# A change to a kernel

A Trainium2 kernel in raw Bass. Each change is traced through the code before it is run; then its result is given, and at the end why.

## The inputs

From the reference program:

~~~python
kernel_name = 'mk_macaron_d1_jaxref_r8_7475c8'
~~~

The reference program's inputs, by name, type and shape:

~~~text
L0_attn_x: float32 [2, 512, 256]
L0_attn_Wq: float32 [256, 128]
L0_attn_Wk: float32 [256, 128]
L0_attn_Wkg1: float32 [256, 16]
L0_attn_Wkg2: float32 [16, 128]
L0_attn_bkg2: float32 [128]
L0_attn_Wv: float32 [256, 256]
L0_attn_Wg: float32 [256, 256]
L0_attn_bg: float32 [256]
L0_attn_Wo: float32 [256, 256]
L0_attn_ln1_w: float32 [256]
L0_attn_ln2_w: float32 [256]
L0_attn_W1: float32 [256, 704]
L0_attn_W3: float32 [256, 704]
L0_attn_W2: float32 [704, 256]
L0_ffn_weight: float32 [256, 256]
L0_ffn_bias: float32 [256]
~~~

## The kernel

This version passes the check below. Parts that the changes do not touch are left out, as marked.

~~~python
from collections import Counter
from contextlib import ExitStack
import numpy as np
import concourse.bass as bass
from concourse import mybir
F32 = mybir.dt.float32
BF16 = mybir.dt.bfloat16
F16 = mybir.dt.float16
ALU = mybir.AluOpType
ACT = mybir.ActivationFunctionType
AX = mybir.AxisListType
P = 128
B, L, D = 2, 512, 256
KC = D // P
H = 16
KD = D // 2 // H
HD = D // H
RANK = 16
HID = 704
FULL = HID // P
LAST = HID - FULL * P
OCT = P // H
QMAX = 127.0
OFFSET = 1536.0
ROUND = 12582912.0 + 0x6600
EPS = 1e-5
NORMALIZER = 16.0
KSCALE = float(D // H) ** -0.5
TABLES = {"exp": "natural_log_exp_and_others", "silu": "silu_and_others"}
TILES = B * L // P
UNITS = [(0, 0, 1), (0, 1, 1), (0, 2, 2), (1, 0, 2), (1, 2, 1), (1, 3, 1)]
NU = len(UNITS)
WIDEST = P * max(count for _, _, count in UNITS)
def whole(block):
    return block.bitcast(F16).rearrange("p (n two) -> p n two", two=2)[:, :, 0]
def batch(u):
    return UNITS[u][0]
def count(u):
    return UNITS[u][2]
def width(u):
    return P * UNITS[u][2]
def first_tile(u):
    b, first, _ = UNITS[u]
    return b * (L // P) + first
def tiles_of(u):
    return first_tile(u), first_tile(u) + count(u)
def tiles(u):
    return slice(*tiles_of(u))
def tokens(u):
    return slice(P * first_tile(u), P * first_tile(u) + width(u))
def own(u):
    _, first, _ = UNITS[u]
    return slice(P * first, P * first + width(u))
ORDER = (0, 2, 4, 6, 1, 3, 5, 7)
GROUP = 4
NG = HD // GROUP
JOINED = [(1024 if u else 512) // width(u) for u in range(NU)]
SCANS = [HD // n for n in JOINED]
CONTINUED = [u for u in range(NU) if UNITS[u][1]]
SHARED = {5: 0}
BIG = 4000.0
PAIRS = 3
def stages(text):
    return [tuple(int(w) if w.isdigit() else w for w in stage.split()) for stage in text.split(",")]
STAGES = {
    "sync": stages(
        "x 0, x 1, x 2, wload kg, x 3, wload wv, x 4, wload wkq, x 5, wload wgo, wload w13, wload w2, load 0 0, "
        "load 0 2, load 0 4, load 0 6, load 0 1, load 0 3, load 0 5, load 0 7, load 1 0, load 1 2, load 1 4, load "
        "1 6, load 1 1, load 1 3, load 1 5, load 1 7, load 2 0, load 2 2, load 2 4, load 2 6, load 2 1, load 2 3, "
        "load 2 5, load 2 7, load 3 0, load 3 2, load 3 4, load 3 6, load 3 1, load 3 3, load 3 5, load 3 7, load "
        "4 0, load 4 2, load 4 4, load 4 6, load 4 1, load 4 3, load 4 5, load 4 7, load 5 0, load 5 2, load 5 4, "
        "load 5 6, load 5 1, load 5 3, load 5 5, load 5 7, store 0, store 1, store 2, store 3, store 4, store 5"),
    "gpsimd": stages(
        "bias, xb 0, xb 1, xb 2, xb 3, xs 1 0, nbz, wvc, xs 1 1, xs 1 2, nm 0, xb 4, xs 1 3, xs 1 4, nm 1, decay "
        "0, xb 5, kv 0 0, kv 0 2, kv 0 4, kv 0 6, xs 1 5, kv 0 1, nrs 3, kv 0 3, kv 0 5, nm 2, nm 3, decay 1, kv "
        "0 7, nrs 4, kv 1 0, kv 1 2, kv 1 4, kv 1 6, kv 1 1, kv 1 3, kv 1 5, kv 1 7, nm 4, decay 2, kv 2 0, kv 2 "
        "2, kv 2 4, kv 2 6, mrs 0, nrs 5, kv 2 1, kv 2 3, nm 5, skip 0, kv 2 5, kv 2 7, kv 3 0, kv 3 2, decay 3, "
        "kv 3 4, mrs 1, kv 3 6, kv 3 1, kv 3 3, kv 3 5, kv 3 7, kv 4 0, mrs 2, kv 4 2, kv 4 4, kv 4 6, kv 4 1, kv "
        "4 3, kv 4 5, kv 4 7, decay 4, kv 5 0, kv 5 2, kv 5 4, skip 1, skip 2, kv 5 6, kv 5 1, decay 5, kv 5 3, "
        "kv 5 5, kv 5 7, x2b 0, mrs 3, mrs 4, x2b 1, x2b 2, skip 3, mrs 5, skip 4, skip 5, xs 2 0, xs 2 1, xs 2 "
        "2, x2b 3, x2b 4, xs 2 3, x2b 5, xs 2 4, xs 2 5"),
    "vector": stages(
        "consts, stats 1 0, stats 1 1, wmax, wround, wqT, amax 1 0, amax 1 1, stats 1 2, stats 1 3, vsum, ffn 1 "
        "0, stats 1 4, moments 0, amax 1 2, norm1 0, amax 1 3, ffn 1 1, stats 1 5, moments 1, ffn 1 2, amax 1 4, "
        "norm1 1, moments 2, ffn 1 3, norm1 2, amax 1 5, ffn 1 4, moments 3, scan 0 0, moments 4, scan 0 1, qs 0 "
        "0, qs 0 1, scan 0 2, scan 0 3, qs 0 2, qs 0 3, ffn 1 5, carry 1 0, og 0, scan 1 0, on 0, qs 1 0, carry 1 "
        "1, res 0, scan 1 1, qs 1 1, moments 5, carry 2 0, og 1, scan 2 0, on 1, scan 2 1, res 1, qs 2 0, qs 2 1, "
        "carry 2 1, hid 0 0, hid 0 1, scan 2 2, hid 0 2, scan 2 3, qs 2 2, qs 2 3, x2 0, scan 3 0, stats 2 0, og "
        "2, on 2, qs 3 0, hid 1 0, res 2, scan 3 1, hid 1 1, scan 3 2, qs 3 1, hid 1 2, scan 3 3, qs 3 2, qs 3 3, "
        "carry 4 0, x2 1, hid 2 0, carry 4 1, scan 4 0, og 3, hid 2 1, on 3, hid 2 2, scan 4 1, res 3, carry 5 0, "
        "carry 5 1, qs 4 0, qs 4 1, stats 2 1, scan 5 0, og 4, x2 2, amax 2 0, on 4, stats 2 2, qs 5 0, res 4, "
        "hid 3 0, scan 5 1, hid 3 1, qs 5 1, hid 3 2, amax 2 1, amax 2 2, og 5, on 5, x2 3, res 5, hid 4 0, hid 4 "
        "1, hid 4 2, stats 2 3, x2 4, hid 5 0, hid 5 1, stats 2 4, ffn 2 0, hid 5 2, amax 2 3, amax 2 4, ffn 2 1, "
        "x2 5, stats 2 5, ffn 2 2, amax 2 5, ffn 2 3, ffn 2 4, ffn 2 5"),
    "scalar": stages(
        "cen 1 0, cen 1 1, wround, wdiag, round 1 0, round 1 1, wqT, hws, xqT 1 0, xqT 1 1, cen 1 2, cen 1 3, cen "
        "1 4, gw, nrs 0, round 1 2, xnT 1 0, xqT 1 2, v 0, round 1 3, nrs 1, z 0, xqT 1 3, round 1 4, k 0, xnT 1 "
        "1, cen 1 5, xqT 1 4, nrs 2, k 1, z 1, v 1, a 0, xnT 1 2, table silu, g 0, g 1, g 2, round 1 5, xin 0, "
        "norm1 3, v 2, xqT 1 5, xnT 1 3, table exp, a 1, osq 0, z 2, xin 1, rstd 0, k 2, norm1 4, xin 2, xnT 1 4, "
        "k 3, z 3, sq 0, v 3, a 2, v 4, osq 1, k 4, norm2 0, z 4, rstd 1, table silu, g 3, norm1 5, xnT 2 0, g 4, "
        "silu 0 0, xnT 1 5, sq 1, xin 3, silu 0 1, silu 0 2, xin 4, table exp, a 3, v 5, k 5, norm2 1, z 5, osq "
        "2, xnT 2 1, rstd 2, table silu, silu 1 0, silu 1 1, sq 2, norm2 2, g 5, xnT 2 2, silu 1 2, silu 2 0, "
        "table exp, a 4, osq 3, table silu, silu 2 1, table exp, rstd 3, table silu, silu 2 2, table exp, a 5, "
        "cen 2 0, sq 3, norm2 3, osq 4, xin 5, xnT 2 3, cen 2 1, rstd 4, table silu, silu 3 0, sq 4, cen 2 2, "
        "norm2 4, silu 3 1, silu 3 2, osq 5, xnT 2 4, round 2 0, round 2 1, table exp, rstd 5, sq 5, table silu, "
        "silu 4 0, round 2 2, norm2 5, silu 4 1, silu 4 2, xnT 2 5, cen 2 3, xqT 2 0, xqT 2 1, silu 5 0, silu 5 "
        "1, silu 5 2, cen 2 4, round 2 3, xqT 2 2, round 2 4, cen 2 5, xqT 2 3, xqT 2 4, round 2 5, xqT 2 5"),
    "tensor": stages(
        "warm0 14, wquant, wscale, xqT 1 0, xqT 1 1, ffn 1 0, warm 5, gatew, warm 5, xnT 1 0, ffn 1 1, xqT 1 2, v "
        "0, ffn 1 2, kz 0, xqT 1 3, warm 8, xnT 1 1, ffn 1 3, q 0, xqT 1 4, kz 1, ffn 1 4, v 1, xnT 1 2, g 0, g "
        "1, g 2, v 2, xqT 1 5, xnT 1 3, kz 2, ffn 1 5, sum 0 0, sum 0 1, q 1, var 0, kz 3, wo 0, xnT 1 4, v 3, "
        "sum 1 0, v 4, kz 4, sum 1 1, q 2, g 3, var 1, xnT 2 0, wo 1, g 4, xnT 1 5, up 0 0, up 0 1, up 0 2, v 5, "
        "kz 5, down 0 0, down 0 1, down 0 2, sum 2 0, sum 2 1, q 3, xnT 2 1, var 2, up 1 0, wo 2, up 1 1, g 5, "
        "down 1 0, down 1 1, xnT 2 2, up 1 2, up 2 0, down 1 2, sum 3 0, sum 3 1, q 4, up 2 1, var 3, up 2 2, wo "
        "3, down 2 0, down 2 1, sum 4 0, sum 4 1, q 5, xnT 2 3, down 2 2, var 4, up 3 0, wo 4, up 3 1, up 3 2, "
        "sum 5 0, sum 5 1, xnT 2 4, down 3 0, var 5, down 3 1, down 3 2, wo 5, up 4 0, up 4 1, up 4 2, xnT 2 5, "
        "down 4 0, down 4 1, xqT 2 0, xqT 2 1, down 4 2, up 5 0, up 5 1, ffn 2 0, up 5 2, down 5 0, xqT 2 2, ffn "
        "2 1, down 5 1, down 5 2, ffn 2 2, xqT 2 3, xqT 2 4, ffn 2 3, ffn 2 4, xqT 2 5, ffn 2 5"),
}
ROTATING = (4, 5, 6, 7)
Q_BANK, O_BANK = 2, 3
PARTS = [min(NG, SCANS[u]) for u in range(NU)]
def keys_of(s):
    if s[0] in ("sum", "q", "warm", "warm0"):
        return []
    if s[0] == "wquant":
        return [("wqT", k) for k in range(KC)]
    if s[0] == "wscale":
        return [("ws",)]
    if s[0] == "up":
        return [("upa", *s[1:]), ("upb", *s[1:])]
    if s[0] == "down":
        return [("x2", s[1])]
    return [s]
def bank_plan():
# ... lines 136 to 139 left out
    for at, s in enumerate(STAGES["tensor"]):
        def idle():
            return min((number for number in ROTATING if number not in held), key=used.get)
        if s[0] == "warm":
            plan[("warm", at)] = (idle(), 0, last.get(idle()))
        for key in keys_of(s):
            n += 1
            if key not in plan:
# ... lines 148 to 150 left out
                last[number] = key
                held.add(number)
            left[key] -= 1
            used[plan[key][0]] = n
            if not left[key]:
                held.discard(plan[key][0])
    return plan
PLAN = bank_plan()
def macaron_block(nc, x, w_ffn, small, gate, w_v, w_kq, w_go, w_up, w_down, out):
    ctx = ExitStack()
    with ctx:
        def sb(name, shape, dt=F32):
            return ctx.enter_context(nc.sbuf_tensor(name, shape, dt))
        def sem(name):
            return ctx.enter_context(nc.semaphore(name))
        x_in = sb("x_in", [P, TILES, D])
        x1 = sb("x1", [P, TILES, D])
        xin = sb("xin", [P, TILES, D])
        cen = sb("cen", [P, TILES, D])
        xqT = sb("xqT", [P, KC, B * L], BF16)
        xT = sb("xT", [P, KC, B * L])
        k_sb = sb("k_sb", [P, B * L])
        v_sb = sb("v_sb", [P, 2 * B * L])
        lg = sb("lg", [P, 2, WIDEST])
        rl = sb("rl", [P, 2, WIDEST])
        gs = sb("gs", [P, 2 * B * L])
        gl = sb("gl", [P, 2, WIDEST])
        gl_first = sb("gl_first", [P, 2])
        first = sb("first", [P, 2])
        kv = sb("kv", [P, sum(HD * width(u) for u in range(NU) if u not in SHARED)])
        qs = sb("qs", [P, 2, OCT * WIDEST])
        osq = sb("osq", [P, 2, 2 * WIDEST])
        og = sb("og", [P, 2, 2 * WIDEST])
        sil = sb("sil", [P, 2, 2 * WIDEST])
        hid = sb("hid", [P, 2, FULL * WIDEST])
        hid_last = sb("hid_last", [P, 2, WIDEST])
        wv = sb("wv", [P, KC, D])
        wkq = sb("wkq", [P, 2, KC, P])
        wgo = sb("wgo", [P, 4, D])
        gw = sb("gw", [P, KC, P])
        wup = sb("wup", [P, KC, 2 * HID])
        w2 = sb("w2", [P, FULL + 1, D])
        vsum = sb("vsum", [P, KC * H])
        ident = sb("ident", [P, P])
        ident16 = sb("ident16", [P, P], F16)
        ones = sb("ones", [P, P])
        zeros = sb("zeros", [P, 512], BF16)
        headmean = sb("headmean", [P, P])
        pick = sb("pick", [P, 2, 32])
        w_in = sb("w_in", [P, 2, D])
        wqT = sb("wqT", [P, KC, D], BF16)
        wdiag = sb("wdiag", [P, 2, P])
        half_ws = sb("half_ws", [P, D])
        smalls = sb("smalls", [P, 7 + D])
# ... lines 205 to 209 left out
        half_exp = sb("half_exp", [P, 2, 2])
        stats = sb("stats", [P, TILES, 6])
        mv = sb("mv", [P, 3, TILES, 2])
        var = sb("var", [P, 2, TILES])
        amax = sb("amax", [P, 2, TILES])
        xs = sb("xs", [P, 2, TILES])
        inv = sb("inv", [P, 2, TILES])
        nvar = sb("nvar", [P, 2, TILES])
        nrs = sb("nrs", [P, 2, TILES])
        nm = sb("nm", [P, 2, TILES])
        ssum = sb("ssum", [P, TILES])
        mrs = sb("mrs", [P, TILES])
        decay = ctx.enter_context(nc.psum_tensor("bank_decay", [P, 1024], F32))
        bank = [None, None] + [ctx.enter_context(nc.psum_tensor(f"bank{i}", [P, 512], F32)) for i in range(2, 8)]
# ... lines 224 to 233 left out
        scalar_step = sem("scalar_step")
        pool_step = sem("pool_step")
        matrices_ready = sem("matrices_ready")
        wscale_ready = sem("wscale_ready")
# ... lines 238 to 259 left out
        v_ready = sem("v_ready")
        v_spread = [[sem(f"v_spread{i}_{c}") for c in range(OCT)] for i in range(2)]
        k_ready = sem("k_ready")
        q_ready = sem("q_ready")
# ... lines 264 to 267 left out
        a_ready = sem("a_ready")
        first_ready = sem("first_ready")
        xin_ready = sem("xin_ready")
        g_ready = sem("g_ready")
        kv_ready = sem("kv_ready")
        scanned = sem("scanned")
        carried = sem("carried")
# ... lines 275 to 318 left out
        def to_fill(key):
            number, _, former = PLAN[key]
            if former:
                nc.tensor.wait_ge(*emptied_by(former))
                if former[0] == "kz":
                    nc.tensor.wait_ge(rl_ready, former[1] + 1)
            return bank[number], filled[number]
        def complete(eng, key):
            number, fills, _ = PLAN[key]
            eng.wait_ge(filled[number], fills)
            return bank[number]
        def rows_of(a, u):
            b, first, count = UNITS[u]
            return a[b, first * P:(first + count) * P, :].rearrange("(i p) c -> p i c", p=P)
        def all_of(a, u):
            return a[:, tiles(u), :].rearrange("p i c -> p (i c)")
        def gated(u):
            return gs[:, 2 * tokens(u).start:2 * tokens(u).stop]
        def segments(u):
            base = sum(HD * width(v) for v in range(SHARED.get(u, u)))
            return kv[:, base:base + HD * width(u)].rearrange("p (s n) -> p s n", n=width(u))
        def values(u):
            return v_sb[:, 2 * tokens(u).start:2 * tokens(u).stop]
        def nth_pair(u, c):
            return OCT * u + ORDER.index(c) + 1
        def pair(c):
            at = 2 * ORDER.index(c)
            return slice(at, at + 2)
        def quads(g):
            return slice(GROUP * g, GROUP * g + GROUP)
        def products(u, par):
            return qs[:, par, 0:OCT * width(u)].rearrange("p (s n) -> p s n", n=width(u))
        def scans_before(u):
            return sum(SCANS[:u])
        def halves_before(u):
            return 2 * sum(v < u for v in CONTINUED)
        def queries(u):
            return bank[Q_BANK][:, 0:width(u)]
# ... lines 357 to 363 left out
        def _(sync):
            for s in STAGES["sync"]:
# ... lines 366 to 382 left out
                elif s[0] == "load":
                    _, u, c = s
                    sync.wait_ge(v_ready, u + 1)
                    if u in SHARED and c == ORDER[0]:
                        former = SHARED[u]
                        sync.wait_ge(qs_ready, NG * (former + 1))
                        sync.wait_ge(carried, halves_before(former + 2))
                    if u >= 2:
                        sync.wait_ge(kv_ready, nth_pair(u - 2, c))
                    n = 2 * width(u)
                    src = values(u)[c::OCT, :]
# ... lines 394 to 401 left out
        def _(pool):
# ... lines 403 to 418 left out
            steps = 0
            def step():
                nonlocal steps
                steps += 1
                return steps
            for s in STAGES["gpsimd"]:
                if s[0] == "bias":
                    pool.wait_ge(small_loaded, 16)
                    pool.tensor_scalar(half_bias[:, :], half_bias[:, :], 0.5, 0.0, ALU.mult, ALU.add
                                       ).then_inc(const_step, 1)
                elif s[0] == "nbz":
                    pool.wait_ge(small_loaded, 16)
                    pool.tensor_scalar(nbz[:, :], bz[:, :], -1.0, 0.0, ALU.mult, ALU.add).then_inc(nbz_ready, 1)
                elif s[0] == "wvc":
                    pool.wait_ge(vsum_ready, 1)
                    for k in range(KC):
                        for t in range(2):
                            half = wv[:, k, t * P:t * P + P].rearrange("p (h c) -> p h c", h=H)
                            ins = pool.tensor_tensor(half, half, vsum[:, k * H:k * H + H].unsqueeze(2).broadcast_to([P, H, OCT]),
                                                     ALU.add)
                        ins.then_inc(wv_ready, 1)
                elif s[0] == "xb":
# ... lines 441 to 443 left out
                    pool.tensor_tensor(x1[:, tiles(u), :], x_in[:, tiles(u), :],
                                       half_bias[:, :].unsqueeze(1).broadcast_to([P, count(u), D]), ALU.add
                                       ).then_inc(xb_ready, 1)
                elif s[0] == "xs":
                    _, st, u = s
                    pool.wait_ge(moments_ready[st], u + 1)
                    pool.tensor_scalar(var[:, st - 1, tiles(u)], mv[:, 2 * st - 2, tiles(u), 1], 1.0, EPS, ALU.mult, ALU.add
                                       ).then_inc(pool_step, 1)
                    pool.wait_ge(pool_step, step())
                    pool.tensor_tensor(var[:, st - 1, tiles(u)], var[:, st - 1, tiles(u)], half_exp[:, 0, 0:count(u)], ALU.pow
                                       ).then_inc(pool_step, 1)
                    pool.wait_ge(pool_step, step())
                    pool.wait_ge(amax_ready[st], u + 1)
                    pool.tensor_tensor(xs[:, st - 1, tiles(u)], amax[:, st - 1, tiles(u)], var[:, st - 1, tiles(u)], ALU.mult
                                       ).then_inc(pool_step, 1)
                    pool.wait_ge(pool_step, step())
                    pool.tensor_scalar(xs[:, st - 1, tiles(u)], xs[:, st - 1, tiles(u)], 1.0 / QMAX, 1e-12, ALU.mult, ALU.max
                                       ).then_inc(xs_ready[st], 1)
                elif s[0] == "nrs":
                    u = s[1]
                    pool.wait_ge(nvar_ready, u + 1)
                    pool.tensor_tensor(nrs[:, :, tiles(u)], nvar[:, :, tiles(u)], half_exp[:, :, 0:count(u)], ALU.pow
                                       ).then_inc(nrs_ready[u], 1)
                elif s[0] == "nm":
                    u = s[1]
                    pool.wait_ge(nrs_ready[u], 1)
                    for r in range(2):
                        ins = pool.tensor_tensor(nm[:, r, tiles(u)], mv[:, 1, tiles(u), 0], nrs[:, r, tiles(u)], ALU.mult)
                    ins.then_inc(pool_step, 1)
                    pool.wait_ge(pool_step, step())
                    pool.tensor_scalar(nm[:, :, tiles(u)], nm[:, :, tiles(u)], -1.0, 0.0, ALU.mult, ALU.add
                                       ).then_inc(nm_ready, 1)
                elif s[0] == "kv":
                    _, u, c = s
                    T = width(u)
                    pool.wait_ge(k_ready, u + 1)
                    pool.wait_ge(v_spread[u % 2][c], 16 * (u // 2 + 1))
                    both = segments(u)[:, pair(c), :]
                    pool.tensor_tensor(both, both, k_sb[:, tokens(u)].unsqueeze(1).broadcast_to([P, 2, T]), ALU.mult
                                       ).then_inc(kv_ready, 1)
                elif s[0] == "decay":
                    u = s[1]
                    T = width(u)
                    pool.wait_ge(rl_ready, u + 1)
                    pool.wait_ge(ln_ready, u + 1)
                    if u >= 2:
                        pool.wait_ge(a_ready, u - 1)
                    pool.tensor_tensor(gl_first[:, u % 2:u % 2 + 1], lg[:, u % 2, 0:1], rl[:, u % 2, 0:1], ALU.add)
                    pool.tensor_tensor(gl[:, u % 2, 1:T], lg[:, u % 2, 1:T], rl[:, u % 2, 1:T], ALU.add
                                       ).then_inc(gl_ready, 1)
                elif s[0] == "mrs":
                    u = s[1]
                    pool.wait_ge(ssum_ready, u + 1)
                    pool.tensor_scalar(mrs[:, tiles(u)], ssum[:, tiles(u)], 1.0 / D, EPS, ALU.mult, ALU.add
                                       ).then_inc(pool_step, 1)
                    pool.wait_ge(pool_step, step())
                    pool.tensor_tensor(mrs[:, tiles(u)], mrs[:, tiles(u)], half_exp[:, 0, 0:count(u)], ALU.pow).then_inc(mrs_ready, 1)
                elif s[0] == "skip":
                    u = s[1]
                    pool.wait_ge(res_ready, u + 1)
                    pool.tensor_tensor(x1[:, tiles(u), :], x1[:, tiles(u), :], xin[:, tiles(u), :], ALU.add
                                       ).then_inc(skip_ready, 1)
                elif s[0] == "x2b":
                    u = s[1]
                    pool.wait_ge(x2_ready, u + 1)
                    pool.wait_ge(const_step, 8)
                    pool.tensor_tensor(xin[:, tiles(u), :], x1[:, tiles(u), :],
                                       half_bias[:, :].unsqueeze(1).broadcast_to([P, count(u), D]), ALU.add
                                       ).then_inc(x2b_ready, 1)
        @block.scalar
        def _(act):
# ... lines 515 to 518 left out
            steps = 0
            def step():
                nonlocal steps
                steps += 1
                return steps
            for s in STAGES["scalar"]:
# ... lines 525 to 560 left out
                elif s[0] == "xqT":
                    _, st, u = s
                    T = width(u)
                    pb = complete(act, s)
                    act.activation(xqT[:, :, tokens(u)], pb[:, 0:KC * T].rearrange("p (k n) -> p k n", k=KC),
                                   ACT.Identity, bias=rounder[:, 1:2]).then_inc(xqT_ready[st], 1)
                elif s[0] == "nrs":
                    u = s[1]
                    act.wait_ge(nvar_ready, u + 1)
                    act.activation(nrs[:, :, tiles(u)], nvar[:, :, tiles(u)], ACT.Ln).then_inc(scalar_step, 1)
                    act.wait_ge(scalar_step, step())
                    act.activation(nrs[:, :, tiles(u)], nrs[:, :, tiles(u)], ACT.Exp, scale=-0.5).then_inc(nrs_ready[u], 1)
                elif s[0] == "norm1":
                    u = s[1]
# ... lines 575 to 579 left out
                elif s[0] == "xnT":
                    _, st, u = s
                    T = width(u)
# ... lines 583 to 589 left out
                elif s[0] == "z":
                    u = s[1]
                    T = width(u)
# ... lines 593 to 604 left out
                elif s[0] == "a":
                    u = s[1]
                    T = width(u)
                    act.wait_ge(gl_ready, u + 1)
                    if u in CONTINUED:
                        if u - 2 in CONTINUED:
                            act.wait_ge(carried, halves_before(u - 1))
                        act.activation(first[:, u % 2:u % 2 + 1], gl_first[:, u % 2:u % 2 + 1], ACT.Exp,
                                       scale=-1.0 / NORMALIZER).then_inc(first_ready, 1)
                    if u:
                        act.wait_ge(scanned, scans_before(u))
                    decays = decay[:, 0:JOINED[u] * T].rearrange("p (s n) -> p s n", n=T)
                    act.activation(decays, gl[:, u % 2, 0:T].unsqueeze(1).broadcast_to([P, JOINED[u], T]), ACT.Exp,
                                   scale=-1.0 / NORMALIZER).then_inc(a_ready, 1)
                elif s[0] == "v":
                    u = s[1]
                    T = width(u)
                    pb = complete(act, s)
                    act.activation(values(u), pb[:, 0:2 * T], ACT.Copy).then_inc(v_ready, 1)
                elif s[0] == "k":
                    u = s[1]
                    T = width(u)
# ... lines 627 to 635 left out
                elif s[0] == "g":
                    u = s[1]
                    T = width(u)
# ... lines 639 to 643 left out
                elif s[0] == "osq":
                    u = s[1]
                    T = width(u)
# ... lines 647 to 650 left out
                elif s[0] == "rstd":
                    u = s[1]
                    T = width(u)
# ... lines 654 to 663 left out
                elif s[0] == "mrs":
                    u = s[1]
                    act.wait_ge(ssum_ready, u + 1)
                    act.activation(mrs[:, tiles(u)], ssum[:, tiles(u)], ACT.Ln, scale=1.0 / D, bias=epsc[:, :]
                                   ).then_inc(scalar_step, 1)
                    act.wait_ge(scalar_step, step())
                    act.activation(mrs[:, tiles(u)], mrs[:, tiles(u)], ACT.Exp, scale=-0.5).then_inc(mrs_ready, 1)
                elif s[0] == "norm2":
                    u = s[1]
# ... lines 673 to 676 left out
                elif s[0] == "silu":
                    _, u, n = s
                    T = width(u)
# ... lines 680 to 690 left out
        def _(pe):
            def project(dst, weights, u):
                for k in range(KC):
                    mm = pe.matmul(dst, weights[k], xT[:, k, tokens(u)], start=(k == 0), stop=(k == KC - 1))
                return mm
            for at, s in enumerate(STAGES["tensor"]):
# ... lines 697 to 728 left out
                elif s[0] in ("xqT", "xnT"):
                    kind, st, u = s
                    T = width(u)
# ... lines 732 to 758 left out
                elif s[0] == "kz":
                    u = s[1]
                    T = width(u)
# ... lines 762 to 767 left out
                elif s[0] == "v":
                    u = s[1]
                    T = width(u)
# ... lines 771 to 776 left out
                elif s[0] == "q":
                    u = s[1]
                    T = width(u)
# ... lines 780 to 784 left out
                elif s[0] == "g":
                    u = s[1]
                    T = width(u)
# ... lines 788 to 793 left out
                elif s[0] == "sum":
                    _, u, par = s
                    T = width(u)
# ... lines 797 to 806 left out
                elif s[0] == "var":
                    u = s[1]
                    T = width(u)
# ... lines 810 to 815 left out
                elif s[0] == "wo":
                    u = s[1]
                    T = width(u)
# ... lines 819 to 826 left out
                elif s[0] == "up":
                    _, u, n = s
                    T = width(u)
# ... lines 830 to 840 left out
                elif s[0] == "down":
                    _, u, n = s
                    T = width(u)
# ... lines 844 to 862 left out
        def _(dve):
            steps = 0
            def step():
                nonlocal steps
                steps += 1
                return steps
            def moments(src, which, u, done):
                for i in range(*tiles_of(u)):
                    ins = dve.bn_stats(stats[:, i, :], src[:, i, :])
                ins.then_inc(vector_step, 1)
                dve.wait_ge(vector_step, step())
                for i in range(*tiles_of(u)):
                    ins = dve.bn_aggr(mv[:, which, i, :], stats[:, i, :])
                ins.then_inc(done, 1)
            for s in STAGES["vector"]:
                if s[0] == "consts":
                    dve.memset(zeros[:, :], 0.0).then_inc(zeros_ready, 1)
                    dve.wait_ge(const_step, 6)
                    dve.tensor_reduce(headmean[:, 0:H], ident[:, :].rearrange("p (m h) -> p h m", h=H), AX.X, ALU.add
                                      ).then_inc(vector_step, 1)
                    dve.wait_ge(vector_step, step())
                    dve.tensor_scalar(headmean[:, H:P].rearrange("p (m h) -> p m h", h=H),
                                      headmean[:, 0:H].unsqueeze(1).broadcast_to([P, OCT - 1, H]), 1.0 / HD, None,
                                      ALU.mult).then_inc(vector_step, 1)
                    dve.wait_ge(vector_step, step())
                    dve.tensor_copy(headmean[:, 0:H], headmean[:, H:2 * H]).then_inc(matrices_ready, 1)
                    for par in range(2):
# ... lines 890 to 892 left out
                elif s[0] == "wmax":
                    dve.wait_ge(w_loaded, 16)
                    dve.tensor_reduce(wst[:, 0:2], w_in[:, :, :], AX.X, ALU.max, apply_absolute_value=True
                                      ).then_inc(vector_step, 1)
                    dve.wait_ge(vector_step, step())
                    dve.tensor_scalar(wst[:, 2:4], wst[:, 0:2], 1e-8, 1.0 / QMAX, ALU.max, ALU.mult
                                      ).then_inc(vector_step, 1)
                    dve.wait_ge(vector_step, step())
                    dve.reciprocal(wst[:, 4:6], wst[:, 2:4]).then_inc(wscale_ready, 1)
                elif s[0] == "wround":
# ... lines 903 to 905 left out
                elif s[0] == "wqT":
                    pb = complete(dve, ("wqT", 1))
                    dve.tensor_scalar(wqT[:, 1, :], pb[:, 0:D], -OFFSET, None, ALU.add).then_inc(wqT_ready[1], 1)
                elif s[0] == "vsum":
                    dve.wait_ge(loaded["wv"], 16)
# ... lines 911 to 913 left out
                    ins.then_inc(vector_step, 1)
                    dve.wait_ge(vector_step, step())
                    dve.tensor_scalar(vsum[:, :], vsum[:, :], -1.0 / HD, None, ALU.mult).then_inc(vsum_ready, 1)
                elif s[0] == "stats":
                    _, st, u = s
                    if st == 1:
                        dve.wait_ge(x_loaded[u], 16)
                    else:
                        dve.wait_ge(x2_ready, u + 1)
                    moments(x_in if st == 1 else x1, 2 * st - 2, u, moments_ready[st])
                elif s[0] == "cen":
                    _, st, u = s
                    src = x_in if st == 1 else x1
                    dve.wait_ge(moments_ready[st], u + 1)
                    for i in range(*tiles_of(u)):
                        ins = dve.tensor_scalar(cen[:, i, :], src[:, i, :], mv[:, 2 * st - 2, i, 0:1], -1.0,
                                                ALU.subtract, ALU.mult)
                    ins.then_inc(centered[st], 1)
                elif s[0] == "xqT":
                    _, st, u = s
                    T = width(u)
                    pb = complete(dve, s)
                    dve.tensor_scalar(xqT[:, :, tokens(u)], pb[:, 0:KC * T].rearrange("p (k n) -> p k n", k=KC),
                                      -OFFSET, None, ALU.add).then_inc(xqT_ready[st], 1)
                elif s[0] == "xnT":
                    _, st, u = s
                    T = width(u)
# ... lines 941 to 943 left out
                    for k in range(KC):
                        ins = dve.tensor_scalar(xT[:, k, tokens(u)], pb[:, k * T:k * T + T],
                                                lnw[:, st - 1, k:k + 1], None, ALU.mult)
                    ins.then_inc(xT_ready[st], 1)
                elif s[0] == "v":
                    u = s[1]
                    T = width(u)
                    pb = complete(dve, s)
                    dve.tensor_copy(values(u), pb[:, 0:2 * T]).then_inc(v_ready, 1)
                elif s[0] == "amax":
                    _, st, u = s
                    dve.wait_ge(centered[st], u + 1)
                    dve.tensor_reduce(amax[:, st - 1, tiles(u)], cen[:, tiles(u), :], AX.X, ALU.max,
                                      apply_absolute_value=True).then_inc(amax_ready[st], 1)
                    dve.wait_ge(amax_ready[st], u + 1)
                    dve.reciprocal(inv[:, st - 1, tiles(u)], amax[:, st - 1, tiles(u)]).then_inc(vector_step, 1)
                    dve.wait_ge(vector_step, step())
                    dve.tensor_scalar(inv[:, st - 1, tiles(u)], inv[:, st - 1, tiles(u)], -QMAX, -EPS ** -0.5 * 1e12,
                                      ALU.mult, ALU.max).then_inc(inv_ready[st], 1)
                elif s[0] == "round":
                    _, st, u = s
                    dve.wait_ge(inv_ready[st], u + 1)
                    for i in range(*tiles_of(u)):
                        ins = dve.tensor_scalar(cen[:, i, :], cen[:, i, :], inv[:, st - 1, i:i + 1], ROUND,
                                                ALU.mult, ALU.add)
                    ins.then_inc(xq_ready[st], 1)
                elif s[0] == "ffn":
                    _, st, u = s
                    pb = complete(dve, s)
# ... lines 973 to 975 left out
                    for i in range(count(u)):
                        tile = first_tile(u) + i
                        ins = dve.scalar_tensor_tensor(out=pb[:, i * D:i * D + D], in0=pb[:, i * D:i * D + D],
                                                       scalar=xs[:, st - 1, tile:tile + 1], in1=half_ws[:, :],
                                                       op0=ALU.mult, op1=ALU.mult)
                    ins.then_inc(vector_step, 1)
                    dve.wait_ge(vector_step, step())
                    if st == 1:
                        dve.wait_ge(xb_ready, u + 1)
                        base, dst = x1, x1
                    else:
                        dve.wait_ge(x2b_ready, u + 1)
                        base, dst = xin, x_in
                    dve.tensor_tensor(all_of(dst, u), all_of(base, u), pb[:, 0:count(u) * D], ALU.add
                                      ).then_inc(ffn_done[st], 1)
                elif s[0] == "moments":
                    u = s[1]
                    dve.wait_ge(ffn_done[1], u + 1)
                    moments(x1, 1, u, vector_step)
                    dve.wait_ge(vector_step, step())
                    dve.tensor_scalar(nvar[:, 0, tiles(u)], mv[:, 1, tiles(u), 1], EPS, None, ALU.add)
                    dve.tensor_scalar(nvar[:, 1, tiles(u)], mv[:, 1, tiles(u), 1], 1.0 + EPS, EPS * EPS,
                                      ALU.mult, ALU.add).then_inc(nvar_ready, 1)
                elif s[0] == "norm1":
                    u = s[1]
                    dve.wait_ge(nrs_ready[u], 1)
                    for i in range(*tiles_of(u)):
                        ins = dve.tensor_scalar(cen[:, i, :], x1[:, i, :], mv[:, 1, i, 0:1],
                                                nrs[:, 1, i:i + 1], ALU.subtract, ALU.mult)
                    ins.then_inc(xn_ready[1][u], 1)
                elif s[0] == "carry":
                    _, u, half = s
                    cols = slice(half * HD // 2, (half + 1) * HD // 2)
                    dve.wait_ge(first_ready, CONTINUED.index(u) + 1)
                    dve.wait_ge(kv_ready, OCT * u + OCT // 2 * (half + 1))
                    dve.wait_ge(scanned, scans_before(u - 1) + SCANS[u - 1] // 2 * (half + 1))
                    dve.scalar_tensor_tensor(out=segments(u)[:, cols, 0], in0=segments(u - 1)[:, cols, width(u - 1) - 1],
                                             scalar=first[:, u % 2:u % 2 + 1], in1=segments(u)[:, cols, 0],
                                             op0=ALU.mult, op1=ALU.add).then_inc(carried, 1)
                elif s[0] == "scan":
                    _, u, g = s
                    n = JOINED[u]
                    dve.wait_ge(a_ready, u + 1)
                    if u in CONTINUED:
                        dve.wait_ge(carried, halves_before(u) + 2 * g // SCANS[u] + 1)
                    else:
                        dve.wait_ge(kv_ready, OCT * u + n // 2 * (g + 1))
                    slot = segments(u)[:, n * g:n * g + n, :].rearrange("p s n -> p (s n)")
                    dve.tensor_tensor_scan(slot, decay[:, 0:n * width(u)], slot, 0.0, ALU.mult, ALU.add
                                           ).then_inc(scanned, 1)
                elif s[0] == "qs":
                    _, u, g = s
                    T = width(u)
                    columns = HD // PARTS[u]
                    par, half = divmod(columns * g, OCT)
                    dve.wait_ge(q_ready, u + 1)
                    dve.wait_ge(scanned, scans_before(u) + -(-SCANS[u] * (g + 1) // PARTS[u]))
                    if u:
                        dve.wait_ge(summed, 2 * u - 1 + par)
                    query = queries(u).unsqueeze(1).broadcast_to([P, columns, T])
                    dve.tensor_tensor(products(u, par)[:, half:half + columns, :],
                                      segments(u)[:, columns * g:columns * g + columns, :], query,
                                      ALU.mult).then_inc(qs_ready, NG // PARTS[u])
                elif s[0] == "og":
                    u = s[1]
                    T = width(u)
# ... lines 1042 to 1044 left out
                    dve.wait_ge(g_ready, u + 1)
                    dve.tensor_tensor(og[:, u % 2, 0:2 * T], gated(u), bank[O_BANK][:, 0:2 * T], ALU.mult
                                      ).then_inc(og_ready, 1)
                elif s[0] == "on":
                    u = s[1]
                    T = width(u)
# ... lines 1051 to 1053 left out
                    rstd = bank[number][:, 0:T].unsqueeze(1).broadcast_to([P, 2, T])
                    rows = og[:, u % 2, 0:2 * T].rearrange("p (t n) -> p t n", t=2)
                    dve.tensor_tensor(rows, rows, rstd, ALU.mult).then_inc(on_ready, 1)
                elif s[0] == "res":
                    u = s[1]
                    pb = complete(dve, ("wo", u))
                    dve.wait_ge(xin_ready, u + 1)
                    dve.tensor_tensor(all_of(xin, u), all_of(xin, u), pb[:, 0:count(u) * D], ALU.add
                                      ).then_inc(res_ready, 1)
                elif s[0] == "hid":
                    _, u, n = s
                    T = width(u)
                    i = PAIRS * u + n
                    if u >= 2:
                        complete(dve, ("x2", u - 2))
                    dve.wait_ge(silu_ready, i + 1)
                    pb = complete(dve, ("upb", u, n))
                    if n < PAIRS - 1:
                        dve.tensor_tensor(hid[:, u % 2, 2 * n * T:2 * n * T + 2 * T], sil[:, i % 2, 0:2 * T],
                                          pb[:, 0:2 * T], ALU.mult).then_inc(hid_ready, 1)
                    else:
                        pa = complete(dve, ("upa", u, n))
                        dve.tensor_tensor(hid[:, u % 2, 2 * n * T:2 * n * T + T], sil[:, i % 2, 0:T], pb[:, 0:T], ALU.mult)
                        dve.tensor_tensor(hid_last[LAST:P, u % 2, 0:T], sil[LAST:P, i % 2, T:2 * T],
                                          pa[LAST:P, T:2 * T], ALU.mult).then_inc(hid_ready, 1)
                elif s[0] == "x2":
                    u = s[1]
                    pb = complete(dve, ("x2", u))
                    dve.wait_ge(skip_ready, u + 1)
                    dve.tensor_tensor(all_of(x1, u), all_of(x1, u), pb[:, 0:count(u) * D], ALU.add
                                      ).then_inc(x2_ready, 1)
def rows(w):
    return w.reshape(-1, P, w.shape[1]).transpose(1, 0, 2)
def by_column(w):
    return w.reshape(-1, H, HD).transpose(0, 2, 1).reshape(-1, D)
def by_halves(w):
    return w.reshape(-1, H, 2, OCT).transpose(0, 2, 1, 3).reshape(-1, D)
def laid_out(L0_attn_x, L0_attn_Wq, L0_attn_Wk, L0_attn_Wkg1, L0_attn_Wkg2, L0_attn_bkg2, L0_attn_Wv, L0_attn_Wg,
             L0_attn_bg, L0_attn_Wo, L0_attn_ln1_w, L0_attn_ln2_w, L0_attn_W1, L0_attn_W3, L0_attn_W2,
# ... lines 1093 to 1112 left out
def kernel(**inputs):
    import concourse.bacc as bacc
    from concourse.bass_utils import run_bass_kernel_spmd
    nc = bacc.Bacc("TRN2", target_bir_lowering=False, num_devices=1)
    arrays = laid_out(**{name: np.asarray(a) for name, a in inputs.items()})
    args = [nc.dram_tensor(name, a.shape, mybir.dt.from_np(a.dtype), kind="ExternalInput").ap()
            for name, a in arrays.items()]
    out = nc.dram_tensor("out", (B, L, D), F32, kind="ExternalOutput").ap()
    macaron_block(nc, *args, out)
    r = run_bass_kernel_spmd(nc, [arrays], core_ids=[0])
    return r.results[0]["out"]
~~~

## The check

Each version is built for the chip and then run in the instruction-level simulator with its race detector on. The run must end, and the outputs must be finite and agree with the reference within bounds. A version can fail by a data race, a semaphore race, a deadlock, NaN or inf, wrong values, a read of memory that it has not written, or a refusal by the build. The simulator fills memory that was never written with NaN and refuses most reads of bytes that still belong to an earlier tile. The race detector takes semaphore waits and drains, with what follows from them, as order. Queue order serves between TensorE's matmuls and transposes, except in the row-tile case below; on another engine it does not order a compute instruction's write after an earlier compute instruction's read, whatever the distance. It also counts as data races, when nothing orders them, two engines on one PSUM bank and 32-partition quadrant, reads included; two matmuls from different row tiles of one tiling mode into one bank and quadrant; and two Pool instructions in which different Q7 cores both read or both write the same 16 partitions, the cores being counted from each operand's start partition. A wait on an engine's compute instruction covers its earlier compute instructions. Most reads of SBUF or PSUM bytes last written under another tensor's name are refused, padding included.

## Change 1, to the kernel above

~~~diff
--- before.py
+++ after.py
@@ -73,25 +73,25 @@
     "gpsimd": stages(
         "bias, xb 0, xb 1, xb 2, xb 3, xs 1 0, nbz, wvc, xs 1 1, xs 1 2, nm 0, xb 4, xs 1 3, xs 1 4, nm 1, decay "
         "0, xb 5, kv 0 0, kv 0 2, kv 0 4, kv 0 6, xs 1 5, kv 0 1, nrs 3, kv 0 3, kv 0 5, nm 2, nm 3, decay 1, kv "
-        "0 7, nrs 4, kv 1 0, kv 1 2, kv 1 4, kv 1 6, kv 1 1, kv 1 3, kv 1 5, kv 1 7, nm 4, decay 2, kv 2 0, kv 2 "
-        "2, kv 2 4, kv 2 6, mrs 0, nrs 5, kv 2 1, kv 2 3, nm 5, skip 0, kv 2 5, kv 2 7, kv 3 0, kv 3 2, decay 3, "
-        "kv 3 4, mrs 1, kv 3 6, kv 3 1, kv 3 3, kv 3 5, kv 3 7, kv 4 0, mrs 2, kv 4 2, kv 4 4, kv 4 6, kv 4 1, kv "
-        "4 3, kv 4 5, kv 4 7, decay 4, kv 5 0, kv 5 2, kv 5 4, skip 1, skip 2, kv 5 6, kv 5 1, decay 5, kv 5 3, "
-        "kv 5 5, kv 5 7, x2b 0, mrs 3, mrs 4, x2b 1, x2b 2, skip 3, mrs 5, skip 4, skip 5, xs 2 0, xs 2 1, xs 2 "
-        "2, x2b 3, x2b 4, xs 2 3, x2b 5, xs 2 4, xs 2 5"),
+        "0 7, nrs 4, kv 1 0, kv 1 2, kv 1 4, kv 1 6, kv 1 1, kv 1 3, kv 1 5, kv 1 7, carry 1 0, carry 1 1, nm 4, "
+        "decay 2, kv 2 0, kv 2 2, kv 2 4, kv 2 6, mrs 0, nrs 5, kv 2 1, kv 2 3, nm 5, skip 0, kv 2 5, kv 2 7, "
+        "carry 2 0, carry 2 1, kv 3 0, kv 3 2, decay 3, kv 3 4, mrs 1, kv 3 6, kv 3 1, kv 3 3, kv 3 5, kv 3 7, kv "
+        "4 0, mrs 2, kv 4 2, kv 4 4, kv 4 6, kv 4 1, kv 4 3, kv 4 5, kv 4 7, decay 4, carry 4 0, carry 4 1, kv 5 "
+        "0, kv 5 2, kv 5 4, skip 1, skip 2, kv 5 6, kv 5 1, decay 5, kv 5 3, kv 5 5, kv 5 7, carry 5 0, carry 5 "
+        "1, x2b 0, mrs 3, mrs 4, x2b 1, x2b 2, skip 3, mrs 5, skip 4, skip 5, xs 2 0, xs 2 1, xs 2 2, x2b 3, x2b "
+        "4, xs 2 3, x2b 5, xs 2 4, xs 2 5"),
     "vector": stages(
         "consts, stats 1 0, stats 1 1, wmax, wround, wqT, amax 1 0, amax 1 1, stats 1 2, stats 1 3, vsum, ffn 1 "
         "0, stats 1 4, moments 0, amax 1 2, norm1 0, amax 1 3, ffn 1 1, stats 1 5, moments 1, ffn 1 2, amax 1 4, "
         "norm1 1, moments 2, ffn 1 3, norm1 2, amax 1 5, ffn 1 4, moments 3, scan 0 0, moments 4, scan 0 1, qs 0 "
-        "0, qs 0 1, scan 0 2, scan 0 3, qs 0 2, qs 0 3, ffn 1 5, carry 1 0, og 0, scan 1 0, on 0, qs 1 0, carry 1 "
-        "1, res 0, scan 1 1, qs 1 1, moments 5, carry 2 0, og 1, scan 2 0, on 1, scan 2 1, res 1, qs 2 0, qs 2 1, "
-        "carry 2 1, hid 0 0, hid 0 1, scan 2 2, hid 0 2, scan 2 3, qs 2 2, qs 2 3, x2 0, scan 3 0, stats 2 0, og "
-        "2, on 2, qs 3 0, hid 1 0, res 2, scan 3 1, hid 1 1, scan 3 2, qs 3 1, hid 1 2, scan 3 3, qs 3 2, qs 3 3, "
-        "carry 4 0, x2 1, hid 2 0, carry 4 1, scan 4 0, og 3, hid 2 1, on 3, hid 2 2, scan 4 1, res 3, carry 5 0, "
-        "carry 5 1, qs 4 0, qs 4 1, stats 2 1, scan 5 0, og 4, x2 2, amax 2 0, on 4, stats 2 2, qs 5 0, res 4, "
-        "hid 3 0, scan 5 1, hid 3 1, qs 5 1, hid 3 2, amax 2 1, amax 2 2, og 5, on 5, x2 3, res 5, hid 4 0, hid 4 "
-        "1, hid 4 2, stats 2 3, x2 4, hid 5 0, hid 5 1, stats 2 4, ffn 2 0, hid 5 2, amax 2 3, amax 2 4, ffn 2 1, "
-        "x2 5, stats 2 5, ffn 2 2, amax 2 5, ffn 2 3, ffn 2 4, ffn 2 5"),
+        "0, qs 0 1, scan 0 2, scan 0 3, qs 0 2, qs 0 3, ffn 1 5, og 0, scan 1 0, on 0, qs 1 0, res 0, scan 1 1, "
+        "qs 1 1, moments 5, og 1, scan 2 0, on 1, scan 2 1, res 1, qs 2 0, qs 2 1, hid 0 0, hid 0 1, scan 2 2, "
+        "hid 0 2, scan 2 3, qs 2 2, qs 2 3, x2 0, scan 3 0, stats 2 0, og 2, on 2, qs 3 0, hid 1 0, res 2, scan 3 "
+        "1, hid 1 1, scan 3 2, qs 3 1, hid 1 2, scan 3 3, qs 3 2, qs 3 3, x2 1, hid 2 0, scan 4 0, og 3, hid 2 1, "
+        "on 3, hid 2 2, scan 4 1, res 3, qs 4 0, qs 4 1, stats 2 1, scan 5 0, og 4, x2 2, amax 2 0, on 4, stats 2 "
+        "2, qs 5 0, res 4, hid 3 0, scan 5 1, hid 3 1, qs 5 1, hid 3 2, amax 2 1, amax 2 2, og 5, on 5, x2 3, res "
+        "5, hid 4 0, hid 4 1, hid 4 2, stats 2 3, x2 4, hid 5 0, hid 5 1, stats 2 4, ffn 2 0, hid 5 2, amax 2 3, "
+        "amax 2 4, ffn 2 1, x2 5, stats 2 5, ffn 2 2, amax 2 5, ffn 2 3, ffn 2 4, ffn 2 5"),
     "scalar": stages(
         "cen 1 0, cen 1 1, wround, wdiag, round 1 0, round 1 1, wqT, hws, xqT 1 0, xqT 1 1, cen 1 2, cen 1 3, cen "
         "1 4, gw, nrs 0, round 1 2, xnT 1 0, xqT 1 2, v 0, round 1 3, nrs 1, z 0, xqT 1 3, round 1 4, k 0, xnT 1 "
@@ -177,6 +177,7 @@
         gl = sb("gl", [P, 2, WIDEST])
         gl_first = sb("gl_first", [P, 2])
         first = sb("first", [P, 2])
+        brought = sb("brought", [P, 2, HD])
         kv = sb("kv", [P, sum(HD * width(u) for u in range(NU) if u not in SHARED)])
         qs = sb("qs", [P, 2, OCT * WIDEST])
         osq = sb("osq", [P, 2, 2 * WIDEST])
@@ -481,6 +482,17 @@
                     both = segments(u)[:, pair(c), :]
                     pool.tensor_tensor(both, both, k_sb[:, tokens(u)].unsqueeze(1).broadcast_to([P, 2, T]), ALU.mult
                                        ).then_inc(kv_ready, 1)
+                elif s[0] == "carry":
+                    _, u, half = s
+                    cols = slice(half * HD // 2, (half + 1) * HD // 2)
+                    pool.wait_ge(first_ready, CONTINUED.index(u) + 1)
+                    pool.wait_ge(kv_ready, OCT * u + OCT // 2 * (half + 1))
+                    pool.wait_ge(scanned, scans_before(u - 1) + SCANS[u - 1] // 2 * (half + 1))
+                    pool.tensor_scalar(brought[:, u % 2, cols], segments(u - 1)[:, cols, width(u - 1) - 1],
+                                       first[:, u % 2:u % 2 + 1], 0.0, ALU.mult, ALU.add).then_inc(pool_step, 1)
+                    pool.wait_ge(pool_step, step())
+                    pool.tensor_tensor(segments(u)[:, cols, 0], segments(u)[:, cols, 0], brought[:, u % 2, cols], ALU.add
+                                       ).then_inc(carried, 1)
                 elif s[0] == "decay":
                     u = s[1]
                     T = width(u)
@@ -1003,15 +1015,6 @@
                         ins = dve.tensor_scalar(cen[:, i, :], x1[:, i, :], mv[:, 1, i, 0:1],
                                                 nrs[:, 1, i:i + 1], ALU.subtract, ALU.mult)
                     ins.then_inc(xn_ready[1][u], 1)
-                elif s[0] == "carry":
-                    _, u, half = s
-                    cols = slice(half * HD // 2, (half + 1) * HD // 2)
-                    dve.wait_ge(first_ready, CONTINUED.index(u) + 1)
-                    dve.wait_ge(kv_ready, OCT * u + OCT // 2 * (half + 1))
-                    dve.wait_ge(scanned, scans_before(u - 1) + SCANS[u - 1] // 2 * (half + 1))
-                    dve.scalar_tensor_tensor(out=segments(u)[:, cols, 0], in0=segments(u - 1)[:, cols, width(u - 1) - 1],
-                                             scalar=first[:, u % 2:u % 2 + 1], in1=segments(u)[:, cols, 0],
-                                             op0=ALU.mult, op1=ALU.add).then_inc(carried, 1)
                 elif s[0] == "scan":
                     _, u, g = s
                     n = JOINED[u]
~~~

### Trace

1. Hunks in order.
 - Pool stages: eight `carry u half` entries are inserted, after `kv 1 7`, after `kv 2 7`, after `decay 4`, and after `kv 5 7`.
 - Vector stages: the same eight are removed.
 - New SBUF tensor `brought` [P, 2, 16].
 - A Pool `carry` branch: waits on `first_ready`, `kv_ready`, `scanned`; a `tensor_scalar` into `brought` (increments `pool_step`); a `tensor_tensor` into `segments(u)[:, cols, 0]` (increments `carried`).
 - The Vector `carry` branch is removed with its three waits.

2. Constants. Widths are 128, 128, 256, 256, 128, 128. `JOINED` is 4, 8, 4, 4, 8, 8, so `SCANS` is 4, 2, 4, 4, 2, 2. `CONTINUED` is [1, 2, 4, 5]. `scans_before` is 0, 4, 6, 10, 14, 16. `halves_before` for units 1, 2, 4, 5 is 0, 2, 4, 6.

3. Legality and space. All carry operands are fp32 SBUF, which Pool may access; no PSUM is touched. The shapes are [P, 8] for output and input, and [P, 1] for `first`; the second scalar is 0.0. The printed large tensors come to about 206,900 bytes per partition, against about 208 KiB usable (the Trainium skill, "SBUF — State Buffer"). `brought` is 128 bytes of that sum or beside it, and the roughly 6 KB left is not visibly consumed; lines 205 to 209 are left out. No refusal is indicated.

4. Arithmetic. The old form was last × first + own. The new form is (last × first + 0.0), then own + that. Values are equal apart from possible last-bit rounding. Every column of `brought` that is read was written by the same stage under that name.

5. Is `brought` read too early? The scalar op has `.then_inc(pool_step, 1)` and then `pool.wait_ge(pool_step, step())`, so the read is ordered. Every other `pool_step` increment also has its own wait, so the count stays exact.

6. Is `brought` overwritten too early? Halves use disjoint columns. Slot 0 serves units 2 and 4, slot 1 units 1 and 5. Between carry 2 1 and carry 4 0 stands `mrs 1`, whose Pool increment is waited on and covers the earlier add. Between carry 1 and carry 5 stand `nm 4` and others, with the same effect. Closed.

7. Inputs of the carry. For u=1 the `scanned` waits are 2 and 4; for u=2, 5 and 6; for u=4, 12 and 14; for u=5, 15 and 16. Each covers the 8 columns read. The `kv_ready` waits are 12/16, 20/24, 36/40, 44/48, and `pair(c)` puts the first four pairs in columns 0 to 7. The pointer scalar is covered by `first_ready` 1 to 4.

8. Scans now read what Pool wrote. Scan 1 0 waits `carried` 1, scan 1 1 waits 2; scans 2 0 and 2 1 wait 3, scans 2 2 and 2 3 wait 4; scan 4 waits 5, 6; scan 5 waits 7, 8. The removed Vector waits on `kv_ready` reach the scan through `carried`, since Pool waited before adding. The other half's carry touches different columns. The removed self-waits on `scanned` are not needed by qs, which has its own `scanned` wait. For `og` and `on`, `og 5, on 5` were already adjacent, so that pair did not rest on a carry between them.

9. Reuse of `first`. `a 4` writes slot 0 after `act.wait_ge(carried, 4)`, which covers carry 2. `a 5` writes slot 1, last read by carry 1, and follows the same wait on the Scalar queue. The Pool read of `first` precedes the add that increments `carried`, with a wait between. Closed.

10. Reuse of the kv slot. Load 5 overwrites unit 0's segments after `qs_ready` 4 and `carried` 2. Both halves of carry 1 read unit 0 before those increments. Closed. `carried` is raised by Pool only, each raise separated from the next by a `pool_step` wait, so no wait can be met by a wrong increment.

11. Deadlock at carry 1? Pool stops until `a 1` starts and scan 0 3 ends. Scan 0 3 needs `a 0` (decay 0) and kv 0 7, all earlier on Pool, and Vector has `moments 4` before it, also independent. `a 1` is preceded on Scalar by `xin 0` and `norm1 3`, whose natural Pool inputs are nm 0 and nm 3, both earlier. `norm1 4`, which may want nm 4, is after `a 1`. No cycle.

12. Deadlock at carry 2? It needs `a 2` and scan 1 1, and it follows mrs 0, nrs 5 and skip 0. Those need sq 0, moments 5 and res 0. On Vector, res 0, scan 1 1 and moments 5 precede scan 2 0. On Scalar, sq 0 precedes `a 2`, and `norm1 4` before it has nm 4, issued after carry 1. `a 2` needs decay 2, earlier on Pool. No cycle.

13. Deadlock at carry 4? It holds back skip 1 and skip 2. Vector x2 1 waits for skip 1 and stands after scan 3 3, the last scan that carry 4 needs. Scalar reaches `a 4` after silu 2 0; PE's up 2 0 precedes down 1 2, so its bank cannot be awaiting x2 1. Hid 1 2, before scan 3 3, uses silu 1 2, before `a 4`. The first activation of `a 4` needs decay 4 and `carried` 4, both earlier on Pool. mrs 2, needed by norm2 2, is also earlier. After carry 4, kv 5 0 needs v 5 and k 5, both before `a 4` on Scalar. Closed on the printed lines; the waits of norm2 are left out.

14. Deadlock at carry 5? It needs `a 5` and scan 4 1. It holds back mrs 3, whose consumer norm2 3 stands after `a 5`, and x2b 0, used by ffn 2 0 late on Vector. Before scan 4 1, Vector wants hid 2 2, hence silu 2 2, before `a 5`; x2 1 has skip 1, earlier on Pool. Decay 5 is earlier too. No cycle. The left-out lines of `bank_plan` and `emptied_by` are not guessed at.

15. Pool neighbours. Every carry operand starts at partition 0, so each Q7 core handles its own 16 partitions. In-place reads of kv products follow the `kv_ready` wait, as the Trainium skill's "GPSIMD Engine Reference" asks only where cores differ.

16. Forecast. No fault was found. The riskiest new access is Pool's add into `segments(u)[:, cols, 0]` against Vector's scan, closed by the scan's wait on `carried`. The riskiest new order is carry 4 ahead of skip 1, closed by x2 1 standing after scan 3 3. The remaining doubt lies in waits left out. A pass is expected.

Verdict before the run: it passes the check (chance of passing: 90 in 100).

### Result

The version passed the check.

## Why change 1 passed

A near version deadlocked:

~~~text
DeadlockException: Deadlock detected!
simulate(): machine quiescent with 22 timeline(s) still parked — deadlock:
  Core 0: PL waits for ACT, ACT waits for PL.
  Core 0: PL is stuck at I-522 (EventSemaphore, just before kernel.py:491): first_ready (Sem200) is 2 and must be >= 3. ACT I-953 (Activation, kernel.py:624) would add 1, but comes 1 instruction after I-952, where ACT is stuck; 1 more instruction would add to it.
  Core 0: ACT is stuck at I-952 (EventSemaphore, just before kernel.py:624): gl_ready (Sem198) is 4 and must be >= 5. PL I-536 (TensorTensor, kernel.py:504) would add 1, but comes 8 instructions after I-522, where PL is stuck; 1 more instruction would add to it.
[cut]
~~~

From that version to this one:

~~~diff
--- before.py
+++ after.py
@@ -77,5 +77,5 @@
         "decay 2, kv 2 0, kv 2 2, kv 2 4, kv 2 6, mrs 0, nrs 5, kv 2 1, kv 2 3, nm 5, skip 0, kv 2 5, kv 2 7, "
         "carry 2 0, carry 2 1, kv 3 0, kv 3 2, decay 3, kv 3 4, mrs 1, kv 3 6, kv 3 1, kv 3 3, kv 3 5, kv 3 7, kv "
-        "4 0, mrs 2, kv 4 2, kv 4 4, kv 4 6, kv 4 1, kv 4 3, kv 4 5, kv 4 7, carry 4 0, carry 4 1, decay 4, kv 5 "
+        "4 0, mrs 2, kv 4 2, kv 4 4, kv 4 6, kv 4 1, kv 4 3, kv 4 5, kv 4 7, decay 4, carry 4 0, carry 4 1, kv 5 "
         "0, kv 5 2, kv 5 4, skip 1, skip 2, kv 5 6, kv 5 1, decay 5, kv 5 3, kv 5 5, kv 5 7, carry 5 0, carry 5 "
         "1, x2b 0, mrs 3, mrs 4, x2b 1, x2b 2, skip 3, mrs 5, skip 4, skip 5, xs 2 0, xs 2 1, xs 2 2, x2b 3, x2b "
~~~

The carries moved to Pool's in-order stream, and each must come after everything on Pool that its waits depend on. The tightest place is `decay 4, carry 4 0, carry 4 1`. Carry 4 0 waits `pool.wait_ge(first_ready, CONTINUED.index(u) + 1)`, which is 3. The third increment of `first_ready` is made by Scalar's `a 4`, which first passes `act.wait_ge(gl_ready, u + 1)`, which is 5. The fifth `gl_ready` increment comes from `decay 4` on Pool. Because decay 4 is issued first, the chain decay 4, a 4, carry 4 runs one way. Scalar's other wait, `carried` at `halves_before(3)` = 4, is met by carry 2, earlier on Pool.

The near version put carry 4 0 and carry 4 1 ahead of decay 4. Its message shows exactly this loop: Pool is stuck with `first_ready` at 2, needing 3; Scalar is stuck with `gl_ready` at 4, needing 5; the Pool instruction that would supply it comes 8 after the stuck one. The rule comes from the code and the message: an engine's later instruction cannot release an earlier wait in its own stream.

On data, the scan's wait on `carried` orders Vector after Pool's add, and a `pool_step` wait orders the add after the write of `brought`.

On a chip. No chip run of this version is shown, and a pass in the simulator leaves that open.

The trace in hindsight. The forecast was right. Step 13 decided it: "The first activation of `a 4` needs decay 4 and `carried` 4, both earlier on Pool" is the very dependence the near version broke. The counts of steps 2, 7, 8 and 9 recompute, as does the total of about 206,900 bytes. Steps 11 and 13 lean on left-out lines for the inputs of `norm1` and the waits of `norm2`, step 8 on those of `og` and `on`, and the bank plan was left open in step 14. The pass settles these for this version in the simulator.

To carry over. When a stage moves to another engine's in-order stream, follow each of its waits through the other engine back to this stream, and check that every instruction found there is issued before the moved stage.
